# A change to a kernel

A Trainium2 kernel in raw Bass for eight cores. Each change is traced through the code before it is run; then its result is given, and at the end why.

## The inputs

From the reference program:

~~~python
kernel_name = 'mk_macaron_d1_jaxref_1024_d0da2c'
~~~

The reference program's inputs, by name, type and shape, before any split over the cores:

~~~text
L0_attn_hidden_states: float32 [8, 4096, 1024]
L0_attn_w_q: float32 [1024, 1024]
L0_attn_w_k: float32 [1024, 1024]
L0_attn_w_v: float32 [1024, 1024]
L0_attn_w_o: float32 [1024, 1024]
L0_attn_gate: float32 [1]
L0_attn_memory: float32 [1024, 1024]
L0_attn_memory_norm: float32 [1024]
L0_ffn_cn_w1: float32 [1024, 1024]
L0_ffn_cn_b1: float32 [1024]
L0_ffn_cn_w2: float32 [1024, 512]
L0_ffn_cn_b2: float32 [512]
L0_ffn_cn_w3: float32 [512, 256]
L0_ffn_cn_b3: float32 [256]
L0_ffn_cn_w4: float32 [256, 1]
L0_ffn_cn_b4: float32 [1]
L0_ffn_gc_w1: float32 [1024, 512]
L0_ffn_gc_b1: float32 [512]
L0_ffn_gc_w2: float32 [512, 256]
L0_ffn_gc_b2: float32 [256]
L0_ffn_gc_w3: float32 [256, 1]
L0_ffn_gc_b3: float32 [1]
L0_ffn_adaptive_range: float32 [1]
~~~

## The kernel

This version passes the check below. Parts that the changes do not touch are left out, as marked.

~~~python
import numpy as np
from contextlib import ExitStack
import concourse.bass as bass
import concourse.mybir as mybir
from concourse.bass_utils import run_bass_kernel_spmd
F32 = mybir.dt.float32
BF16 = mybir.dt.bfloat16
AF = mybir.ActivationFunctionType
ALU = mybir.AluOpType
AX = mybir.AxisListType
D = 1024
SEQ = 4096
DT = 8
T = 512
NB = SEQ // T
NTT = 4
LN_EPS = 1e-5
EPS = 1e-6
P_B1, P_B2, P_B3, P_GB1, P_GB2, P_MN, P_W4, P_GW3 = 0, 8, 12, 14, 18, 20, 28, 30
# ... lines 20 to 23 left out
NG = 24
# ... lines 25 to 33 left out
def qk_key(n):
    return "QK", QK_ORDER[n // 16][n % 16 // 8], n // 16, n % 8
# ... lines 36 to 41 left out
class Signal:
# ... lines 43 to 47 left out
    def up(self, key, by=1):
        self.n += by
        self.counts[key] = self.n
        return self.sem, by
    def at(self, key):
        if self.final:
            return self.sem, self.counts[key]
        return self.sem, self.counts.get(key, 1)
    def now(self):
        return self.sem, self.n
class Banks:
# ... lines 59 to 62 left out
    def take(self, key):
        self.slots[key] = (self.n % 8, self.n // 8)
        self.n += 1
        return self.slots[key]
    def at(self, key):
        if self.final:
            return self.slots[key]
        return self.slots.get(key, (0, 0))
# ... lines 71 to 74 left out
def emit(plan, final):
# ... lines 76 to 78 left out
    def din(name, shape):
        return nc.dram_tensor(name, shape, F32, kind="ExternalInput").ap()
# ... lines 81 to 90 left out
    gw2 = din("gw2", [512, 256])
    packed = din("packed", [128, P_N])
# ... lines 93 to 99 stand in the diff
    def sb(name, shape, dt, off=None):
        n = int(np.prod(shape[1:])) * (4 if dt == F32 else 2)
        if off is None:
            off = top[0]
            top[0] += -(-n // 32) * 32
        return nc.alloc_sbuf_tensor_at(name, shape, dt, offset=off), off
    w1, _ = sb("w1", [128, DT, D], BF16)
    w2, _ = sb("w2", [128, DT, 512], BF16)
    w3, _ = sb("w3", [128, 4, 256], BF16)
    w4r, _ = sb("w4r", [128, 2, 128], BF16)
    gw3r, _ = sb("gw3r", [128, 2, 128], BF16)
    wq_sb, xa = sb("wq_sb", [128, DT, D], BF16)
    wk_sb, _ = sb("wk_sb", [128, DT, D], BF16)
    wvo, _ = sb("wvo", [128, DT, D], BF16)
    wmo, xa3 = sb("wmo", [128, DT, D], BF16)
    spill, _ = sb("spill", [128, 2, DT, T], BF16, xa)
    x0_ring, _ = sb("x0_ring", [128, 8, D], F32, xa + 16384)
    wv_st, _ = sb("wv_st", [128, DT, D], BF16, xa)
    wo_st, _ = sb("wo_st", [128, DT, D], BF16, xa + 16384)
    mem_st, _ = sb("mem_st", [128, DT, D], BF16, xa)
    gw1a, _ = sb("gw1a", [128, DT, 512], BF16, xa3)
    gw2a, _ = sb("gw2a", [128, 4, 256], BF16, xa3 + 8192)
    gw1c, _ = sb("gw1c", [128, DT, 512], BF16, xa + 16384)
    gw2c, _ = sb("gw2c", [128, 4, 256], BF16, xa + 16384 + 8192)
    s_f, sf = sb("s_f", [128, DT, D], F32)
    s_bf, sbf = sb("s_bf", [128, DT, D], BF16)
    u_a, _ = sb("u_a", [128, 2, DT, T], BF16, sf)
    v_a, _ = sb("v_a", [128, 2, DT, T], BF16, sf + 16384)
    u_c, _ = sb("u_c", [128, 2, DT, T], BF16, sf)
    v_c, _ = sb("v_c", [128, 2, DT, T], BF16, sf + 16384)
    p1_a, _ = sb("p1_a", [128, DT, T], BF16, sbf)
    h1_a, _ = sb("h1_a", [128, DT, T], BF16, sbf + 8192)
    p1_c, _ = sb("p1_c", [128, DT, T], BF16, sbf)
    h1_c, _ = sb("h1_c", [128, DT, T], BF16, sbf + 8192)
    xt, _ = sb("xt", [128, 2, DT, T], BF16)
    xr, _ = sb("xr", [128, 4, D], F32)
    xtok, _ = sb("xtok", [128, NTT, D], BF16)
    r0 = top[0]
    top[0] += 40960
    ffn = {}
    for ph in "AC":
        ffn[ph] = dict(
            w1n=sb("w1n_" + ph, [128, 4, D], BF16, r0 if ph == "A" else xa)[0],
# ... lines 143 to 150 stand in the diff
    tq_7, _ = sb("tq_7", [128, NTT, D], F32, sf)
    tq_c, _ = sb("tq_c", [128, NTT, D], F32, xa + 32768)
    ffn["A"].update(u=u_a, v=v_a, p1=p1_a, h1=h1_a)
    ffn["C"].update(u=u_c, v=v_c, p1=p1_c, h1=h1_c)
# ... lines 155 to 167 stand in the diff
    onesz, _ = sb("onesz", [128, 128], BF16)
    pack, _ = sb("pack", [128, P_N], F32)
    ones32, _ = sb("ones32", [128, 128], F32, r0 + 24576)
    iota_a, _ = sb("iota_a", [128, 128], F32, r0 + 28672)
    iota_b, _ = sb("iota_b", [128, 128], F32, r0 + 29696)
    half, _ = sb("half", [128, 2], F32)
    misc, _ = sb("misc", [128, 16], F32)
# ... lines 175 to 179 left out
    bnq, _ = sb("bnq", [128, 2, NTT, 4, 6], F32)
    mv, _ = sb("mv", [128, 2, NTT, 2], F32)
    st_r, _ = sb("st_r", [128, 32], F32)
    st_nm, _ = sb("st_nm", [128, 32], F32)
    st_nmr, _ = sb("st_nmr", [128, 32], F32)
    st_hr, _ = sb("st_hr", [128, 32], F32)
    st_ir, _ = sb("st_ir", [128, 32], F32, r0 + 24064)
    st_q, _ = sb("st_q", [128, 32], F32, r0 + 24192)
    st_mup, _ = sb("st_mup", [128, 32], F32, r0 + 24320)
    tmp, _ = sb("tmp", [128, 12, 4], F32)
    qsum, _ = sb("qsum", [128, NTT, 4], F32)
    ck, _ = sb("ck", [128, 3, NTT], F32, r0 + 24448)
    tk, _ = sb("tk", [128, 2, 8, NTT], F32)
    rlm, _ = sb("rlm", [128, 2, 2, NTT], F32, r0 + 35840)
    macc, _ = sb("macc", [128, DT, NB], F32)
    msum, _ = sb("msum", [128, DT], F32, r0 + 31744)
    m_bf, _ = sb("m_bf", [128, DT], BF16, r0 + 31776)
    h1g, _ = sb("h1g", [128, 4], BF16, r0 + 31808)
    h2g, _ = sb("h2g", [128, 2], BF16, r0 + 31840)
    zacc, _ = sb("zacc", [128, DT], F32, r0 + 35904)
    zf, _ = sb("zf", [128, DT], F32, r0 + 35936)
    assert top[0] <= 229344, top[0]
    ps = nc.alloc_psum_tensor("ps", [128, 8, 512], F32)
    def sem(name):
        return st.enter_context(nc.semaphore(name))
    def sig(name):
        return Signal(sem(name), plan.setdefault(name, {}), final)
    bank_full = [sem(f"bank_full{i}") for i in range(8)]
    bank_free = [sem(f"bank_free{i}") for i in range(8)]
    banks = Banks(plan.setdefault("banks", {}), final)
    const_ld = sig("const_ld")
    x0_ld = [sig(f"x0_ld{i}") for i in range(8)]
    xr_ld = [sig(f"xr_ld{i}") for i in range(4)]
    xr_st = [sig(f"xr_st{i}") for i in range(4)]
# ... lines 214 to 220 stand in the diff
    wv_ld = sig("wv_ld")
    mem_ld = sig("mem_ld")
# ... lines 223 to 227 left out
    misc_ok = sig("misc_ok")
# ... lines 229 to 234 stand in the diff
    pre_ok = sig("pre_ok")
# ... lines 236 to 238 left out
    tok_ok = sig("tok_ok")
    x_ok = sig("x_ok")
    xs_ok = sig("xs_ok")
    tq_ok = sig("tq_ok")
    zinit_ok = sig("zinit_ok")
# ... lines 244 to 251 stand in the diff
    def spread_buffer(ph, b, tt):
# ... lines 253 to 261 left out
    def full_at(key):
        bk, use = banks.at(key)
        return bank_full[bk], use + 1
    def freed_at(key):
        bk, use = banks.at(key)
        return bank_free[bk], use + 1
    def tensor_program(te):
        def take(key):
            bk, use = banks.take(key)
            if use:
                te.wait_ge(bank_free[bk], use)
            return bk
        def transposes(ph, b):
            for bk2 in range(4):
                bk = take(("T", ph, b, bk2))
                dst = ps[:, bk, :].bitcast(BF16)
                for half_ in range(2):
                    dt = 2 * bk2 + half_
                    for tt in range(NTT):
                        if bk2 == 0 and half_ == 0:
                            te.wait_ge(*xn_ok.at((ph, b, tt)))
                        i = te.transpose(out=dst[:, half_ * T + tt * 128:half_ * T + tt * 128 + 128],
                                         in_=xtok[:, tt, dt * 128:(dt + 1) * 128],
                                         identity=idb[:, :])
                i.then_inc(bank_full[bk], 1)
# ... lines 287 to 339 left out
        def gnet(ph, layer):
            g1, g2 = (gw1a, gw2a) if ph == "A" else (gw1c, gw2c)
            bk = take(("G", ph, layer))
            if layer == 1:
                te.wait_ge(*gw_ld.at(ph))
                te.wait_ge(*msum_ok.at(ph))
                for et in range(4):
                    for dt in range(DT):
                        i = te.matmul(out=ps[:, bk, et:et + 1], lhsT=g1[:, dt, et * 128:(et + 1) * 128],
                                      rhs=m_bf[:, dt:dt + 1], start=(dt == 0), stop=(dt == DT - 1),
                                      skip_group_check=True)
            elif layer == 2:
                te.wait_ge(*freed_at(("G", ph, 1)))
                for et in range(2):
                    for kt in range(4):
                        i = te.matmul(out=ps[:, bk, et:et + 1], lhsT=g2[:, kt, et * 128:(et + 1) * 128],
                                      rhs=h1g[:, kt:kt + 1], start=(kt == 0), stop=(kt == 3),
                                      skip_group_check=True)
            else:
                te.wait_ge(*freed_at(("G", ph, 2)))
                for kt in range(2):
                    i = te.matmul(out=ps[:, bk, 0:1], lhsT=gw3r[:, kt, :], rhs=h2g[:, kt:kt + 1],
                                  start=(kt == 0), stop=(kt == 1), skip_group_check=True)
            i.then_inc(bank_full[bk], 1)
# ... lines 364 to 374 left out
        def value_group(b, g):
# ... lines 376 to 386 left out
            i.then_inc(bank_full[bk], 1)
        def qk_group(b, which, et):
            if b == 0 and et == 0:
                te.wait_ge(*wqk_ld["qk".index(which)].at("ld"))
            w_sb = wq_sb if which == "q" else wk_sb
            bk = take(("QK", which, b, et))
            for dt in range(DT):
# ... lines 394 to 408 stand in the diff
            for jt in range(NTT):
                bk = take(("A", b, jt))
                n = T - jt * 128
                for dt in range(DT):
                    i = te.matmul(out=ps[:, bk, 0:n], lhsT=sk[:, dt, jt * 128:(jt + 1) * 128],
                                  rhs=sq[:, dt, jt * 128:T], start=(dt == 0), stop=(dt == DT - 1))
                i.then_inc(bank_full[bk], 1)
# ... lines 416 to 429 stand in the diff
                te.wait_ge(*freed_at(("F", "m", 14)))
                te.wait_ge(*freed_at(("F", "m", 15)))
            if tt == 0 and eh == 0:
                te.wait_ge(*freed_at(("QK", "q", b, DT - 1)))
# ... lines 434 to 439 left out
        def local_out(b, tt, eh):
# ... lines 441 to 449 left out
            for jt in range(tt + 1):
                o = A_OFF[jt] + (tt - jt) * 128
                i = te.matmul(out=ps[:, bk, :], lhsT=a_t[:, o:o + 128],
                              rhs=v_sb[:, jt, eh * T:(eh + 1) * T],
                              start=(b == 0 and jt == 0), stop=(jt == tt))
            i.then_inc(bank_full[bk], 1)
# ... lines 456 to 462 stand in the diff
                              rhs=v_sb[:, jt, eh * T:(eh + 1) * T],
                              start=(jt == 0), stop=(jt == NTT - 1))
            i.then_inc(bank_full[bk], 1)
# ... lines 466 to 473 left out
                    fold_group("v" if b == 2 else "m", g)
# ... lines 475 to 490 stand in the diff
                  start=True, stop=True).then_inc(bank_full[bk], 1)
        for b in range(NB):
            transposes("P", b)
# ... lines 494 to 503 left out
        for layer in (1, 2, 3):
            gnet("A", layer)
        for b in range(NB):
            for k in range(3):
                if b > 0 or k > 0:
# ... lines 509 to 522 stand in the diff
            denominators(b)
# ... lines 524 to 528 left out
            if b < NB - 1:
                for g in range(16):
# ... lines 531 to 537 stand in the diff
    def scalar_program(s):
        def normalize(ph, b, tt):
# ... lines 540 to 549 stand in the diff
                src, scale, bias = x0_ring[:, i % 8, :], st_r[:, i:i + 1], st_nmr[:, i:i + 1]
            elif ph == "A":
                s.wait_ge(*x_ok.at((ph, i)))
# ... lines 553 to 577 stand in the diff
        def k_group(ph, b, g):
            et = g // 3
            if g % 3 != 0:
                return
            bk, use = banks.at(("UV", ph, b, g))
            if et >= 2:
                s.wait_ge(*freed_at(("UV", ph, b, g - 4)))
            elif b > 0:
                s.wait_ge(*freed_at(("UV", ph, b - 1, NG + g - 4)))
            s.wait_ge(bank_full[bk], use + 1)
            s.activation(out=ffn[ph]["kt"][:, et % 2, :], in_=ps[:, bk, :],
                         func=AF.Copy).then_inc(bank_free[bk], 1)
# ... lines 590 to 603 left out
        def gelu1(ph, b, k, p):
# ... lines 605 to 610 left out
            if p == 0 and ph == "C" and b == 0 and k == 0:
                s.wait_ge(*full_at(("PL", NB - 1, 3, 1)))
# ... lines 613 to 620 stand in the diff
                s.activation(out=ffn[ph]["h2"][:, et, :], in_=ps[:, bk, :], func=AF.Gelu,
                             bias=pack[:, P_B2 + et:P_B2 + et + 1]).then_inc(bank_free[bk], 1)
        def gelu3(ph, b, k):
            for et in range(2):
                bk, use = banks.at(("L3", ph, b, k, et))
                s.wait_ge(bank_full[bk], use + 1)
                s.activation(out=ffn[ph]["h3"][:, et, :], in_=ps[:, bk, :], func=AF.Gelu,
                             bias=pack[:, P_B3 + et:P_B3 + et + 1]).then_inc(bank_free[bk], 1)
# ... lines 629 to 635 left out
        def gnet(ph, layer):
            bk, use = banks.at(("G", ph, layer))
            s.wait_ge(bank_full[bk], use + 1)
            if layer == 1:
                for et in range(4):
                    i = s.activation(out=h1g[:, et:et + 1], in_=ps[:, bk, et:et + 1], func=AF.Gelu,
                                     bias=pack[:, P_GB1 + et:P_GB1 + et + 1])
            elif layer == 2:
                for et in range(2):
                    i = s.activation(out=h2g[:, et:et + 1], in_=ps[:, bk, et:et + 1], func=AF.Gelu,
                                     bias=pack[:, P_GB2 + et:P_GB2 + et + 1])
            else:
                i = s.activation(out=gtan[ph], in_=ps[:, bk, 0:1], func=AF.Tanh, scale=0.5,
                                 bias=gb3h)
            i.then_inc(bank_free[bk], 1)
        def fold_group(which, g):
# ... lines 652 to 655 left out
            dst = wvo if which == "v" else wmo
# ... lines 657 to 672 left out
        def cycle(ph, b, k):
# ... lines 674 to 683 left out
            if ph == "A" and b > 1 and k == 0:
# ... lines 685 to 692 stand in the diff
            gelu3(ph, b, k)
# ... lines 694 to 704 stand in the diff
                spread(ph, b - 1, 3)
                if ph == "A":
                    normalize("A", b - 1, 2)
        def elu(b, which, et):
            n = qk_index(which, b, et)
# ... lines 710 to 726 stand in the diff
            s.activation(out=s_bf[:, dt, eh * T:(eh + 1) * T], in_=s_f[:, dt, eh * T:(eh + 1) * T],
                         func=AF.Copy).then_inc(*sbf_ok.up((b, g)))
        nc.scalar.preload_act_table_set("gelu_and_others")
        s.wait_ge(*const_ld.at("pack"))
        s.activation(out=tg, in_=pack[:, P_GATE:P_GATE + 1], func=AF.Tanh,
                     scale=0.5).then_inc(*gate_ok.up("gate"))
# ... lines 733 to 756 left out
        normalize("A", NB - 2, 3)
# ... lines 758 to 764 stand in the diff
                for et in range(DT):
                    elu(b, which, et)
                if b == 0 and which == "k":
                    for tt in range(NTT):
# ... lines 769 to 784 stand in the diff
            for k in range(3):
                cycle("C", b, k)
        for tt in range(NTT):
            spread("C", NB - 1, tt)
    def vector_program(v):
        def step(i):
            i.then_inc(*dve_seq.up(dve_seq.n))
            v.wait_ge(*dve_seq.now())
        def statistics(ph, b, tt):
            if tt == 0 and b >= 2:
                v.wait_ge(*stat2_ok.at((ph, b - 2)))
            elif tt == 0 and ph == "B":
                v.wait_ge(*stat2_ok.at(("P", NB - 2 + b)))
            if ph == "P":
                v.wait_ge(*x0_ld[(4 * b + tt) % 8].at(4 * b + tt))
                src = x0_ring[:, (4 * b + tt) % 8, :]
            else:
                v.wait_ge(*freed_at(("PL", b, tt, 1)))
                src = xr[:, tt, :]
            for q in range(4):
                i = v.bn_stats(out=bnq[:, b % 2, tt, q, :], in_=src[:, q * 256:(q + 1) * 256])
            step(i)
            v.bn_aggr(out=mv[:, b % 2, tt, :],
                      in_=bnq[:, b % 2, tt, :, :]).then_inc(*bn_ok.up((ph, b, tt)))
# ... lines 809 to 826 stand in the diff
                i.then_inc(bank_free[bk], 1)
        def uv_group(ph, b, g):
# ... lines 829 to 834 left out
            v.wait_ge(bank_full[bk], use + 1)
# ... lines 836 to 840 left out
            else:
                v.tensor_tensor(out=ffn[ph]["v"][:, b % 2, et, :], in0=ps[:, bk, :],
                                in1=ffn[ph]["kt"][:, et % 2, :],
                                op=ALU.add).then_inc(bank_free[bk], 1)
        def feature_sums(ph, b):
            if ph == "A" and b < 2:
                v.wait_ge(*freed_at(("T", "P", b, 1)))
                v.wait_ge(*freed_at(("T", "P", b, 3)))
            else:
                v.wait_ge(*xt_ld[b % 2].at((ph, b)))
# ... lines 851 to 857 stand in the diff
                            op=ALU.add).then_inc(*xs_ok.up((ph, b)))
        def prepare_w1(ph):
# ... lines 860 to 862 left out
            else:
                v.wait_ge(*freed_at(("QK", "q", NB - 1, DT - 1)))
# ... lines 865 to 869 left out
            if ph == "A":
                step(i)
                v.tensor_tensor(out=w1[:, 4:6, :], in0=w1[:, 4:6, :], in1=w1[:, 0:2, :],
                                op=ALU.subtract)
# ... lines 874 to 882 stand in the diff
        def coupling_offset(ph):
            v.wait_ge(*freed_at(("G", ph, 3)))
            v.tensor_scalar(out=c0[ph], in0=gtan[ph], scalar1=ar7, scalar2=0.1, op0=ALU.mult,
                            op1=ALU.add).then_inc(*c0_ok.up(ph))
            v.wait_ge(*c0_ok.at(ph))
        def token_couplings(ph, b):
            v.wait_ge(*freed_at(("L4", ph, b, 2)))
            if b > 0:
                v.wait_ge(*tok_ok.at((ph, b - 1)))
# ... lines 892 to 936 left out
        def fold_group(which, g):
# ... lines 938 to 941 left out
            dst = wvo if which == "v" else wmo
# ... lines 943 to 968 left out
        def elu(b, which, et):
# ... lines 970 to 974 left out
            if which == "q":
                v.scalar_tensor_tensor(out=sq[:, et, :], in0=ps[:, bk, :], scalar=1.0,
                                       in1=ebuf[:, n % 2, :], op0=ALU.add,
# ... lines 978 to 1002 stand in the diff
                v.wait_ge(bank_full[bk], use + 1)
                v.tensor_tensor(out=a_t[:, A_OFF[jt]:A_OFF[jt] + n], in0=ps[:, bk, 0:n],
                                in1=mask[:, 0:n], op=ALU.mult).then_inc(bank_free[bk], 1)
            if b == 0:
                for tt in range(NTT):
# ... lines 1008 to 1022 stand in the diff
            step(v.tensor_scalar(out=rlm[:, 0, 1, :], in0=rlm[:, 1, 1, :], scalar1=gact,
# ... lines 1024 to 1026 left out
            if b < NB - 1:
                if b == 0:
# ... lines 1029 to 1037 stand in the diff
                    x = xr[:, tt, eh * T:(eh + 1) * T]
                    bk, use = banks.at(("PM", b, tt, eh))
                    v.wait_ge(bank_full[bk], use + 1)
                    v.scalar_tensor_tensor(out=x, in0=ps[:, bk, :], scalar=rlm[:, 0, 1, tt:tt + 1],
                                           in1=x, op0=ALU.mult, op1=ALU.add).then_inc(bank_free[bk], 1)
                    v.wait_ge(bank_free[bk], use + 1)
                    bk, use = banks.at(("PL", b, tt, eh))
                    v.wait_ge(bank_full[bk], use + 1)
# ... lines 1046 to 1082 left out
        bk, use = banks.at(("ACTIVE",))
# ... lines 1084 to 1111 left out
                    cycle("A", b, k)
        token_couplings("A", NB - 1)
# ... lines 1114 to 1131 stand in the diff
            combine("C", NB - 1, tt)
    def gpsimd_program(g):
        def step(i):
            i.then_inc(*pool_seq.up(pool_seq.n))
            g.wait_ge(*pool_seq.now())
        def tt_(o, a, b, op):
            step(g.tensor_tensor(out=o, in0=a, in1=b, op=op))
        def ts_(o, a, s1, s2, op0, op1=None):
            if op1 is None:
                step(g.tensor_scalar(out=o, in0=a, scalar1=s1, scalar2=None, op0=op0))
            else:
                step(g.tensor_scalar(out=o, in0=a, scalar1=s1, scalar2=s2, op0=op0, op1=op1))
        def statistics(ph, b):
            c = slice(4 * b, 4 * b + 4)
            mean, var = mv[:, b % 2, :, 0], mv[:, b % 2, :, 1]
            t0, t1, t2 = tmp[:, 0, :], tmp[:, 1, :], tmp[:, 2, :]
            g.wait_ge(*bn_ok.at((ph, b, NTT - 1)))
            ts_(t0, var, LN_EPS, None, ALU.add)
            tt_(st_r[:, c], t0, half[:, 0:1].broadcast_to([128, 4]), ALU.pow)
            ts_(st_nm[:, c], mean, -1.0, None, ALU.mult)
# ... lines 1152 to 1170 stand in the diff
            t = [tmp[:, i, :] for i in range(12)]
            g.wait_ge(*ctr_ok.at((ph, b)))
            g.wait_ge(*c0_ok.at(ph))
            if b > 1:
                g.wait_ge(*x_ok.at((ph, 4 * (b - 2) + 3)))
                if ph == "A":
                    g.wait_ge(*xn_ok.at((ph, b - 2, 3)))
# ... lines 1178 to 1210 left out
            g.tensor_scalar(out=o[7], in0=o[0], scalar1=1.0, scalar2=None,
                            op0=ALU.mult).then_inc(*tok_ok.up((ph, b)))
        def store_tile(ph, b, tt):
            dst = {"A": x1_d, "B": x2_d, "C": out}[ph]
            i = 4 * b + tt
# ... lines 1216 to 1232 stand in the diff
                            in_=src[t * 128:(t + 1) * 128, :]).then_inc(*signal.up(key, 16))
        g.iota(iota_a[:, :], [[1, 128]], channel_multiplier=0,
# ... lines 1235 to 1240 left out
        g.memset(qsum[:, :, :], 0.0).then_inc(*iota_ok.up("iota"))
# ... lines 1242 to 1245 left out
        statistics("P", 1)
        load(gw1a, gw1, DT, gw_ld, "A", 512)
        load(gw2a, gw2, 4, gw_ld, "A", 256)
# ... lines 1249 to 1256 stand in the diff
        g.wait_ge(*spill_st[1].at(NB - 1))
        load(wv_st, wv, DT, wv_ld, "ld", D)
        for b in range(1, NB + 1):
# ... lines 1260 to 1265 stand in the diff
                load(mem_st, memT, DT, mem_ld, "ld", D)
            if b == 5:
# ... lines 1268 to 1270 left out
            if b == 6:
# ... lines 1272 to 1288 stand in the diff
                store_tile("C", b - 1, 3)
            for tt in range(3 if b < NB - 1 else NTT):
                store_tile("C", b, tt)
        for tt in range(NTT):
            g.wait_ge(*xr_st[tt].at(xr_item("C", 4 * (NB - 1) + tt)))
    def sync_program(q):
# ... lines 1295 to 1306 left out
        def load_xt(ph, b):
            src = {"A": xn1_d, "B": xn2_d, "C": xn3_d}[ph]
            n = xt_item(ph, b) - 2
            if n < NB:
                q.wait_ge(*freed_at(("UV", "A", n, NG - 1)))
            elif n < 2 * NB:
                q.wait_ge(*freed_at(("QK", QK_ORDER[n - NB][1], n - NB, DT - 1)))
            else:
# ... lines 1315 to 1327 stand in the diff
                q.wait_ge(*xn_ok.at(("P", (i - 8) // 4, i % 4)))
            q.dma_start(out=x0_ring[:, i % 8, :],
                        in_=hs[i * 128:(i + 1) * 128, :]).then_inc(*x0_ld[i % 8].up(i, 16))
        load_tiles("A", 0)
        load_xt("A", 2)
        load_xt("A", 3)
        for b in range(1, NB):
            if b + 3 < NB:
                load_xt("A", b + 3)
            elif b < NB - 1:
                load_xt("B", b + 3 - NB)
# ... lines 1339 to 1344 stand in the diff
                load_xt("C", b + 2 - NB)
        load_tiles("C", 0)
# ... lines 1347 to 1350 left out
            load_tiles("C", b)
# ... lines 1352 to 1397 left out
~~~

## The check

Each version is built for the chip and then run in the instruction-level simulator with its race detector on. The run must end, and the outputs must be finite and agree with the reference within bounds. A version can fail by a data race, a semaphore race, a deadlock, NaN or inf, wrong values, a read of memory that it has not written, or a refusal by the build. The simulator fills memory that was never written with NaN and refuses most reads of bytes that still belong to an earlier tile. The race detector takes semaphore waits and drains, with what follows from them, as order. Queue order serves between TensorE's matmuls and transposes, except in the row-tile case below; on another engine it does not order a compute instruction's write after an earlier compute instruction's read, whatever the distance. It also counts as data races, when nothing orders them, two engines on one PSUM bank and 32-partition quadrant, reads included; two matmuls from different row tiles of one tiling mode into one bank and quadrant; and two Pool instructions in which different Q7 cores both read or both write the same 16 partitions, the cores being counted from each operand's start partition. A wait on an engine's compute instruction covers its earlier compute instructions. Most reads of SBUF or PSUM bytes last written under another tensor's name are refused, padding included.

## Change 1, to the kernel above

~~~diff
--- before.py
+++ after.py
@@ -93,7 +93,8 @@
     out = nc.dram_tensor("out", [SEQ, D], F32, kind="ExternalOutput").ap()
     xn1_d = nc.dram_tensor("xn1_d", [NB, 128, DT, T], BF16, kind="Internal").ap()
     xn2_d = nc.dram_tensor("xn2_d", [NB, T, D], BF16, kind="Internal").ap()
-    xn3_d = nc.dram_tensor("xn3_d", [NB, 128, DT, T], BF16, kind="Internal").ap()
+    xn3_d = nc.dram_tensor("xn3_d", [NB, T, D], BF16, kind="Internal").ap()
+    sk_d = nc.dram_tensor("sk_d", [NB - 1, D, T], BF16, kind="Internal").ap()
     x1_d = nc.dram_tensor("x1_d", [SEQ, D], F32, kind="Internal").ap()
     x2_d = nc.dram_tensor("x2_d", [SEQ, D], F32, kind="Internal").ap()
     top = [1152]
@@ -143,8 +144,8 @@
             h2=sb("h2_" + ph, [128, 4, T], BF16, r0 + 16384)[0],
             h3=sb("h3_" + ph, [128, 2, T], BF16, r0 + 20480)[0],
             ctr=sb("ctr_" + ph, [128, 12, 32], F32, r0 + 22528)[0],
-            kt=sb("kt_" + ph, [128, 2, T], F32, r0 + 32768)[0],
-            xs=sb("xs_" + ph, [128, 4, T], BF16, r0 + 36864)[0],
+            kt=sb("kt_" + ph, [128, 2, T], F32, r0 + 32768 if ph == "A" else xa + 8192)[0],
+            xs=sb("xs_" + ph, [128, 4, T], BF16, r0 + 36864 if ph == "A" else xa + 12288)[0],
             cbf=sb("cbf_" + ph, [128, T], BF16, r0 + 30720)[0],
             th=sb("th_" + ph, [128, 3, T], F32, r0 + 24576)[0])
     tq_a, _ = sb("tq_a", [128, 2, D], F32, r0 + 8192)
@@ -155,13 +156,10 @@
     v_sb, _ = sb("v_sb", [128, NTT, D], BF16, r0)
     skt, _ = sb("skt", [128, NTT, D], BF16, r0 + 8192)
     sk, _ = sb("sk", [128, DT, T], BF16, r0 + 16384)
-    stage3, _ = sb("stage3", [128, DT, T], BF16, r0 + 16384)
     sq, _ = sb("sq", [128, DT, T], BF16, r0 + 24576)
     a_t, _ = sb("a_t", [128, 1280], BF16, r0 + 32768)
     ebuf, _ = sb("ebuf", [128, 2, T], BF16, r0 + 36864)
-    den_sb, _ = sb("den_sb", [128, T], F32, r0 + 36864)
-    zmn, _ = sb("zmn", [128, DT, 128], BF16, r0 + 38912)
-    dtr, _ = sb("dtr", [128, NTT, 32], F32, r0 + 35328)
+    zmn, _ = sb("zmn", [128, DT, 2], BF16, r0 + 38912)
     A_OFF = [0, 512, 896, 1152]
     idb, _ = sb("idb", [128, 128], BF16)
     mask, _ = sb("mask", [128, T], BF16)
@@ -214,7 +212,9 @@
     xt_ld = [sig(f"xt_ld{i}") for i in range(2)]
     spill_st = [sig(f"spill_st{i}") for i in range(2)]
     xn2_st = [sig(f"xn2_st{i}") for i in range(4)]
-    xn_st = sig("xn_st")
+    xn3_st = [sig(f"xn3_st{i}") for i in range(4)]
+    sk_st = sig("sk_st")
+    skt_ld = sig("skt_ld")
     w1_ld = sig("w1_ld")
     w2_ld = sig("w2_ld")
     gw_ld = sig("gw_ld")
@@ -229,6 +229,7 @@
     bn_ok = sig("bn_ok")
     stat_ok = sig("stat_ok")
     stat2_ok = sig("stat2_ok")
+    nrm_ok = sig("nrm_ok")
     xn_ok = sig("xn_ok")
     w1n_ok = sig("w1n_ok")
     mul_ok = sig("mul_ok")
@@ -244,8 +245,6 @@
     msum_ok = sig("msum_ok")
     c0_ok = sig("c0_ok")
     e_ok = sig("e_ok")
-    den_ok = sig("den_ok")
-    dtr_ok = sig("dtr_ok")
     rlm_ok = sig("rlm_ok")
     zmn_ok = sig("zmn_ok")
     sbf_ok = sig("sbf_ok")
@@ -394,15 +393,16 @@
                 i = te.matmul(out=ps[:, bk, :], lhsT=w_sb[:, dt, et * 128:(et + 1) * 128],
                               rhs=xt[:, b % 2, dt, :], start=(dt == 0), stop=(dt == DT - 1))
             i.then_inc(bank_full[bk], 1)
-        def sk_transposes(b):
-            te.wait_ge(*freed_at(("QK", "k", b, DT - 1)))
-            for tt in range(NTT):
-                bk = take(("ST", b, tt))
-                dst = ps[:, bk, :].bitcast(BF16)
-                for dt in range(DT):
-                    i = te.transpose(out=dst[:, dt * 128:(dt + 1) * 128],
-                                     in_=sk[:, dt, tt * 128:(tt + 1) * 128], identity=idb[:, :])
-                i.then_inc(bank_full[bk], 1)
+        def token_sums(b):
+            bk = take(("M", b))
+            for dt in range(DT):
+                for tt in range(NTT):
+                    if dt == 0:
+                        te.wait_ge(*xn_ok.at(("B", b, tt)))
+                    i = te.matmul(out=ps[:, bk, dt:dt + 1], lhsT=xtok[:, tt, dt * 128:(dt + 1) * 128],
+                                  rhs=onesz[:, 0:1], start=(tt == 0), stop=(tt == NTT - 1),
+                                  skip_group_check=True)
+            i.then_inc(bank_full[bk], 1)
         def scores(b):
             te.wait_ge(*freed_at(("QK", "q", b, DT - 1)))
             te.wait_ge(*freed_at(("QK", "k", b, DT - 1)))
@@ -416,14 +416,16 @@
         def denominators(b):
             bk = take(("D", b))
             te.wait_ge(*zmn_ok.at(b))
-            for dt in range(DT):
-                te.matmul(out=ps[:, bk, :], lhsT=zmn[:, dt, :], rhs=sq[:, dt, :],
-                          start=(dt == 0), stop=False)
-            for jt in range(NTT):
-                te.wait_ge(*freed_at(("A", b, jt)))
-                n = T - jt * 128
-                i = te.matmul(out=ps[:, bk, jt * 128:T], lhsT=onesz[:, :],
-                              rhs=a_t[:, A_OFF[jt]:A_OFF[jt] + n], start=False, stop=(jt == NTT - 1))
+            for tt in range(NTT):
+                o = ps[:, bk, 2 * tt:2 * tt + 2]
+                for dt in range(DT):
+                    te.matmul(out=o, lhsT=sq[:, dt, tt * 128:(tt + 1) * 128], rhs=zmn[:, dt, :],
+                              start=(dt == 0), stop=False, skip_group_check=True)
+                te.wait_ge(*freed_at(("A", b, tt)))
+                for jt in range(tt + 1):
+                    a = A_OFF[jt] + (tt - jt) * 128
+                    i = te.matmul(out=o, lhsT=a_t[:, a:a + 128], rhs=onesz[:, 0:2], start=False,
+                                  stop=(jt == tt), skip_group_check=True)
             i.then_inc(bank_full[bk], 1)
         def memory_out(b, tt, eh):
             if b == 0 and tt == 0 and eh == 0:
@@ -456,7 +458,7 @@
         def state_group(b, g):
             dt, eh = g // 2, g % 2
             if g == 0:
-                te.wait_ge(*freed_at(("ST", b, NTT - 1)))
+                te.wait_ge(*skt_ld.at(b))
             bk = take(("S", b, g))
             for jt in range(NTT):
                 i = te.matmul(out=ps[:, bk, :], lhsT=skt[:, jt, dt * 128:(dt + 1) * 128],
@@ -475,16 +477,10 @@
         def cycle(ph, b, k):
             layer2(ph, b, k)
             filler(ph, b, k, 0)
-            if ph == "C" and b == 0 and k == 0:
-                gnet("C", 1)
             layer3(ph, b, k)
             filler(ph, b, k, 1)
-            if ph == "C" and b == 0 and k == 0:
-                gnet("C", 2)
             layer4(ph, b, k)
             filler(ph, b, k, 2)
-            if ph == "C" and b == 0 and k == 0:
-                gnet("C", 3)
         bk = take(("ACTIVE",))
         te.wait_ge(*misc_ok.at("mn"))
         te.matmul(out=ps[:, bk, 0:1], lhsT=ones32[:, :], rhs=mnp,
@@ -509,14 +505,12 @@
                     cycle("A", b, k)
         for b in range(NB):
             if b > 0:
-                transposes("B", b - 1)
+                token_sums(b - 1)
                 for g in range(8):
                     value_group(b, g)
             for which in QK_ORDER[b]:
                 for et in range(DT):
                     qk_group(b, which, et)
-            if b < NB - 1:
-                sk_transposes(b)
             scores(b)
             memory_out(b, 0, 0)
             memory_out(b, 0, 1)
@@ -531,7 +525,10 @@
                     state_group(b, g)
         for g in range(NG):
             uv_group("C", 0, g)
-        transposes("B", NB - 1)
+            if g == 11:
+                token_sums(NB - 1)
+            if g in (13, 16, 19):
+                gnet("C", (13, 16, 19).index(g) + 1)
         for b in range(NB):
             for k in range(3):
                 cycle("C", b, k)
@@ -540,10 +537,12 @@
             i = 4 * b + tt
             if ph == "A" and b > 0:
                 s.wait_ge(*xn2_st[tt].at(b - 1))
-            elif ph == "B" and b == 0:
-                s.wait_ge(*xn2_st[tt].at(NB - 1))
+            elif ph == "B":
+                s.wait_ge(*(xn3_st[tt].at(b - 1) if b > 0 else xn2_st[tt].at(NB - 1)))
+                if b > 0 and tt == 0:
+                    s.wait_ge(*full_at(("M", b - 1)))
             elif tt == 0 and (ph, b) != ("P", 0):
-                s.wait_ge(*full_at(("T", ph, b - 1, 3) if b > 0 else ("T", "P", NB - 1, 3)))
+                s.wait_ge(*full_at(("T", "P", b - 1 if ph == "P" else NB - 1, 3)))
             if ph == "P":
                 s.wait_ge(*x0_ld[i % 8].at(i))
                 s.wait_ge(*stat_ok.at((ph, b)))
@@ -553,25 +552,20 @@
                 src, scale, bias = (xr[:, tt, :], tk[:, b % 2, 5, tt:tt + 1],
                                     tk[:, b % 2, 6, tt:tt + 1])
             else:
-                s.wait_ge(*stat_ok.at((ph, b)))
+                s.wait_ge(*nrm_ok.at((b, tt)))
                 src, scale, bias = xr[:, tt, :], st_r[:, i:i + 1], st_nmr[:, i:i + 1]
             s.activation(out=xtok[:, tt, :], in_=src, func=AF.Identity, scale=scale,
                          bias=bias).then_inc(*xn_ok.up((ph, b, tt)))
         def transposed(ph, b):
             if ph == "P" and b >= 4:
                 s.wait_ge(*spill_st[b % 2].at(b - 2))
-            if ph == "B" and b > 0:
-                s.wait_ge(*xn_st.at((ph, b - 1)))
             for bk2 in range(2):
                 bk, use = banks.at(("T", ph, b, bk2))
                 src = ps[:, bk, :].bitcast(BF16)
                 s.wait_ge(bank_full[bk], use + 1)
                 for half_ in range(2):
                     dt = 2 * bk2 + half_
-                    if ph == "P":
-                        dst = xt[:, b, dt, :] if b < 2 else spill[:, b % 2, dt, :]
-                    else:
-                        dst = stage3[:, dt, :]
+                    dst = xt[:, b, dt, :] if b < 2 else spill[:, b % 2, dt, :]
                     i = s.activation(out=dst, in_=src[:, half_ * T:(half_ + 1) * T],
                                      func=AF.Copy, accum_out=macc[:, dt, b:b + 1])
                 i.then_inc(bank_free[bk], 1)
@@ -613,8 +607,6 @@
             s.activation(out=pair(ffn[ph]["h1"], p), in_=src,
                          func=AF.Gelu).then_inc(*h1_ok.up((ph, b, k, p)))
         def gelu2(ph, b, k):
-            if ph == "C" and b == 0 and k == 0:
-                s.wait_ge(*xn_st.at(("B", NB - 1)))
             for et in range(4):
                 bk, use = banks.at(("L2", ph, b, k, et))
                 s.wait_ge(bank_full[bk], use + 1)
@@ -685,8 +677,6 @@
                 normalize("A", b - 2, 3)
             gelu2(ph, b, k)
             filler(ph, b, k, 0)
-            if ph == "C" and b == 0 and k == 0:
-                gnet("C", 1)
             if k == 2 and b + 1 < NB:
                 for p in range(3):
                     gelu1(ph, b + 1, 0, p)
@@ -694,11 +684,7 @@
             filler(ph, b, k, 1)
             if k == 2 and b + 1 < NB:
                 gelu1(ph, b + 1, 0, 3)
-            if ph == "C" and b == 0 and k == 0:
-                gnet("C", 2)
             tanh4(ph, b, k)
-            if ph == "C" and b == 0 and k == 0:
-                gnet("C", 3)
             if b > 0 and k < 2:
                 spread(ph, b - 1, 2 * k)
             if b > 0 and k == 2:
@@ -710,17 +696,9 @@
             bk, use = banks.at(("QK", which, b, et))
             if n >= 2:
                 s.wait_ge(*freed_at(qk_key(n - 2)))
-            if b > 0 and n % 16 == 0:
-                s.wait_ge(*dtr_ok.at(b - 1))
             s.wait_ge(bank_full[bk], use + 1)
             s.activation(out=ebuf[:, n % 2, :], in_=ps[:, bk, :],
                          func=AF.Exp).then_inc(*e_ok.up(n))
-        def denominators(b):
-            bk, use = banks.at(("D", b))
-            s.wait_ge(bank_full[bk], use + 1)
-            s.wait_ge(*freed_at(qk_key(16 * b + 15)))
-            s.activation(out=den_sb[:, :], in_=ps[:, bk, :],
-                         func=AF.Copy).then_inc(bank_free[bk], 1)
         def state_group(b, g):
             dt, eh = g // 2, g % 2
             s.wait_ge(*freed_at(("S", b, g)))
@@ -758,7 +736,6 @@
         nc.scalar.preload_act_table_set("exp_and_others")
         for b in range(NB):
             if b > 0:
-                transposed("B", b - 1)
                 for g in range(8):
                     value_group(b, g)
             for which in QK_ORDER[b]:
@@ -769,16 +746,19 @@
                         spread("A", NB - 1, tt)
                     for tt in range(NTT):
                         normalize("A", NB - 1, tt)
-            denominators(b)
             for tt in range(NTT):
+                if b == NB - 1 and tt == NTT - 1:
+                    k_group("C", 0, 0)
+                    k_group("C", 0, 3)
                 normalize("B", b, tt)
             if b < NB - 1:
                 for g in range(16):
                     state_group(b, g)
         nc.scalar.preload_act_table_set("gelu_and_others")
-        for g in range(NG):
+        for g in range(6, NG):
             k_group("C", 0, g)
-        transposed("B", NB - 1)
+            if g in (13, 16, 19):
+                gnet("C", (13, 16, 19).index(g) + 1)
         for p in range(4):
             gelu1("C", 0, 0, p)
         for b in range(NB):
@@ -809,18 +789,13 @@
         def transposed(ph, b):
             if ph == "P" and b >= 4:
                 v.wait_ge(*spill_st[b % 2].at(b - 2))
-            if ph == "B" and b > 0:
-                v.wait_ge(*xn_st.at((ph, b - 1)))
             for bk2 in range(2, 4):
                 bk, use = banks.at(("T", ph, b, bk2))
                 src = ps[:, bk, :].bitcast(BF16)
                 v.wait_ge(bank_full[bk], use + 1)
                 for half_ in range(2):
                     dt = 2 * bk2 + half_
-                    if ph == "P":
-                        dst = xt[:, b, dt, :] if b < 2 else spill[:, b % 2, dt, :]
-                    else:
-                        dst = stage3[:, dt, :]
+                    dst = xt[:, b, dt, :] if b < 2 else spill[:, b % 2, dt, :]
                     i = v.tensor_scalar(out=dst, in0=src[:, half_ * T:(half_ + 1) * T],
                                         scalar1=1.0, scalar2=0.0, op0=ALU.mult, op1=ALU.add,
                                         accum_out=macc[:, dt, b:b + 1])
@@ -851,7 +826,7 @@
             if b > 0:
                 v.wait_ge(*full_at(("UV", ph, b - 1, NG - 3)))
             elif ph == "C":
-                v.wait_ge(*full_at(("D", NB - 1)))
+                v.wait_ge(*full_at(("QK", "q", NB - 1, DT - 1)))
             x, xs = xt[:, b % 2], ffn[ph]["xs"]
             v.tensor_tensor(out=xs[:, 0:2, :], in0=x[:, 0:2, :], in1=x[:, 4:6, :], op=ALU.add)
             v.tensor_tensor(out=xs[:, 2:4, :], in0=x[:, 6:8, :], in1=x[:, 2:4, :],
@@ -874,9 +849,16 @@
                 i = v.tensor_tensor(out=w1[:, 2:4, :], in0=w1[:, 2:4, :], in1=w1[:, 6:8, :],
                                     op=ALU.subtract)
             i.then_inc(*w1n_ok.up(ph))
+        def token_sums(b):
+            bk, use = banks.at(("M", b))
+            v.wait_ge(bank_full[bk], use + 1)
+            v.tensor_copy(out=macc[:, :, b], in_=ps[:, bk, 0:DT]).then_inc(bank_free[bk], 1)
         def mean_of_tokens(ph):
-            v.wait_ge(*freed_at(("T", "P" if ph == "A" else "B", NB - 1, 1)))
-            v.wait_ge(*freed_at(("T", "P" if ph == "A" else "B", NB - 1, 3)))
+            if ph == "A":
+                v.wait_ge(*freed_at(("T", "P", NB - 1, 1)))
+                v.wait_ge(*freed_at(("T", "P", NB - 1, 3)))
+            else:
+                v.wait_ge(*freed_at(("M", NB - 1)))
             step(v.tensor_reduce(out=msum[:, :], in_=macc[:, :, :], axis=AX.X, op=ALU.add))
             v.tensor_scalar(out=m_bf[:, :], in0=msum[:, :], scalar1=1.0 / SEQ, scalar2=None,
                             op0=ALU.mult).then_inc(*msum_ok.up(ph))
@@ -978,25 +960,18 @@
                                        op1=ALU.max).then_inc(bank_free[bk], 1)
             else:
                 if et == 0:
-                    v.wait_ge(*(xn_st.at(("B", b - 1)) if b else tok_ok.at(("A", NB - 1))))
+                    v.wait_ge(*(sk_st.at(b - 1) if b else tok_ok.at(("A", NB - 1))))
                 v.scalar_tensor_tensor(out=sk[:, et, :], in0=ps[:, bk, :], scalar=1.0,
                                        in1=ebuf[:, n % 2, :], op0=ALU.add, op1=ALU.max,
                                        accum_out=zacc[:, et:et + 1]).then_inc(bank_free[bk], 1)
         def attention(b):
             if b == 0:
                 step(v.memset(zmn[:, :, :], 0.0))
-                v.tensor_copy(out=zmn[:, :, 1:128:32],
-                              in_=pack[:, P_MN:P_MN + DT].unsqueeze(2).broadcast_to([128, DT, 4])
-                              ).then_inc(*zmn_ok.up(0))
+                v.tensor_copy(out=zmn[:, :, 1],
+                              in_=pack[:, P_MN:P_MN + DT]).then_inc(*zmn_ok.up(0))
             for which in QK_ORDER[b]:
                 for et in range(DT):
                     elu(b, which, et)
-            if b < NB - 1:
-                for tt in range(NTT):
-                    bk, use = banks.at(("ST", b, tt))
-                    v.wait_ge(bank_full[bk], use + 1)
-                    v.tensor_copy(out=skt[:, tt, :],
-                                  in_=ps[:, bk, :].bitcast(BF16)).then_inc(bank_free[bk], 1)
             for jt in range(NTT):
                 bk, use = banks.at(("A", b, jt))
                 n = T - jt * 128
@@ -1008,15 +983,12 @@
                     combine("A", NB - 1, tt)
             if b == NB - 1:
                 prepare_w1("C")
-            v.wait_ge(*freed_at(("D", b)))
-            for q in range(4):
-                i = v.transpose(out=dtr[32 * q:32 * q + 32, :, :],
-                                in_=den_sb[32 * q:32 * q + 32, :].rearrange(
-                                    "p (a t) -> p a t", t=128)[:, :, 32 * q:32 * q + 32])
-            i.then_inc(*dtr_ok.up(b))
-            v.wait_ge(*dtr_ok.at(b))
-            step(v.tensor_scalar(out=rlm[:, 0, :, :], in0=dtr[:, :, 0:2].rearrange("p t c -> p c t"),
-                                 scalar1=EPS, scalar2=None, op0=ALU.max))
+            bk, use = banks.at(("D", b))
+            v.wait_ge(bank_full[bk], use + 1)
+            v.tensor_scalar(out=rlm[:, 0, :, :],
+                            in0=ps[:, bk, 0:2 * NTT].rearrange("p (t c) -> p c t", c=2),
+                            scalar1=EPS, scalar2=None, op0=ALU.max).then_inc(bank_free[bk], 1)
+            v.wait_ge(bank_free[bk], use + 1)
             step(v.reciprocal(out=rlm[:, 1, :, :], in_=rlm[:, 0, :, :]))
             v.tensor_scalar(out=rlm[:, 0, 0, :], in0=rlm[:, 1, 0, :], scalar1=omg,
                             scalar2=None, op0=ALU.mult)
@@ -1029,9 +1001,7 @@
                     step(v.tensor_copy(out=zf[:, :], in_=zacc[:, :]))
                 else:
                     step(v.tensor_tensor(out=zf[:, :], in0=zf[:, :], in1=zacc[:, :], op=ALU.add))
-                v.tensor_copy(out=zmn[:, :, 0:128:32],
-                              in_=zf[:, :].unsqueeze(2).broadcast_to([128, DT, 4])
-                              ).then_inc(*zmn_ok.up(b + 1))
+                v.tensor_copy(out=zmn[:, :, 0], in_=zf[:, :]).then_inc(*zmn_ok.up(b + 1))
             for tt in range(NTT):
                 v.wait_ge(*xr_ld[tt].at(xr_item("B", 4 * b + tt)))
                 for eh in range(2):
@@ -1114,18 +1084,18 @@
         combine("A", NB - 2, 3)
         for b in range(NB):
             if b > 0:
-                transposed("B", b - 1)
+                token_sums(b - 1)
             attention(b)
         for g in range(NG):
             uv_group("C", 0, g)
+            if g == 11:
+                token_sums(NB - 1)
+                mean_of_tokens("C")
         feature_sums("C", 1)
-        transposed("B", NB - 1)
-        mean_of_tokens("C")
+        coupling_offset("C")
         for b in range(NB):
             for k in range(3):
                 cycle("C", b, k)
-                if b == 0 and k == 0:
-                    coupling_offset("C")
         token_couplings("C", NB - 1)
         combine("C", NB - 2, 3)
         for tt in range(NTT):
@@ -1152,19 +1122,31 @@
             g.tensor_tensor(out=st_nmr[:, c], in0=st_nm[:, c], in1=st_r[:, c],
                             op=ALU.mult).then_inc(*stat_ok.up((ph, b)))
             ts_(st_hr[:, c], st_r[:, c], 0.5, None, ALU.mult)
-            if ph == "P":
-                tt_(st_ir[:, c], t0, half[:, 1:2].broadcast_to([128, 4]), ALU.pow)
-                tt_(t1, var, st_r[:, c], ALU.mult)
-                tt_(st_q[:, c], t1, st_r[:, c], ALU.mult)
-                tt_(qsum[:, :, :], bnq[:, b % 2, :, :, 1], bnq[:, b % 2, :, :, 4], ALU.add)
-                tt_(t0, qsum[:, :, 2], qsum[:, :, 3], ALU.subtract)
-                tt_(t1, qsum[:, :, 1], qsum[:, :, 0], ALU.subtract)
-                tt_(t2, t0, t1, ALU.add)
-                tt_(t0, t2, st_hr[:, c], ALU.mult)
-                ts_(st_mup[:, c], t0, 0.25, None, ALU.mult)
+            tt_(st_ir[:, c], t0, half[:, 1:2].broadcast_to([128, 4]), ALU.pow)
+            tt_(t1, var, st_r[:, c], ALU.mult)
+            tt_(st_q[:, c], t1, st_r[:, c], ALU.mult)
+            tt_(qsum[:, :, :], bnq[:, b % 2, :, :, 1], bnq[:, b % 2, :, :, 4], ALU.add)
+            tt_(t0, qsum[:, :, 2], qsum[:, :, 3], ALU.subtract)
+            tt_(t1, qsum[:, :, 1], qsum[:, :, 0], ALU.subtract)
+            tt_(t2, t0, t1, ALU.add)
+            tt_(t0, t2, st_hr[:, c], ALU.mult)
+            ts_(st_mup[:, c], t0, 0.25, None, ALU.mult)
             g.wait_ge(*stat_ok.at((ph, b)))
             g.tensor_scalar(out=tmp[:, 3, :], in0=st_hr[:, c], scalar1=1.0, scalar2=None,
                             op0=ALU.mult).then_inc(*stat2_ok.up((ph, b)))
+        def tile_statistics(b, tt):
+            n = 4 * b + tt
+            mean, var = mv[:, b % 2, tt, 0:1], mv[:, b % 2, tt, 1:2]
+            g.wait_ge(*bn_ok.at(("B", b, tt)))
+            ts_(tmp[:, 0, 0:1], var, LN_EPS, None, ALU.add)
+            tt_(st_r[:, n:n + 1], tmp[:, 0, 0:1], half[:, 0:1], ALU.pow)
+            ts_(st_nm[:, n:n + 1], mean, -1.0, None, ALU.mult)
+            g.tensor_tensor(out=st_nmr[:, n:n + 1], in0=st_nm[:, n:n + 1], in1=st_r[:, n:n + 1],
+                            op=ALU.mult).then_inc(*nrm_ok.up((b, tt)))
+            i = g.tensor_scalar(out=st_hr[:, n:n + 1], in0=st_r[:, n:n + 1], scalar1=0.5,
+                                scalar2=None, op0=ALU.mult)
+            if tt == NTT - 1:
+                i.then_inc(*stat2_ok.up(("B", b)))
         def couplings(ph, b):
             c = slice(4 * b, 4 * b + 4)
             o = [tk[:, b % 2, i, :] for i in range(8)]
@@ -1216,17 +1198,15 @@
             g.wait_ge(*(freed_at(("PL", b, tt, 1)) if ph == "B" else x_ok.at((ph, i))))
             g.dma_start(out=dst[i * 128:(i + 1) * 128, :],
                         in_=xr[:, tt, :]).then_inc(*xr_st[tt].up(xr_item(ph, i), 16))
-            if ph == "A":
-                g.wait_ge(*xn_ok.at((ph, b, tt)))
-                g.dma_start(out=xn2_d[b, tt * 128:(tt + 1) * 128, :],
-                            in_=xtok[:, tt, :]).then_inc(*xn2_st[tt].up(b, 16))
-        def store_xn(ph, b):
-            g.wait_ge(*freed_at(("T", ph, b, 1)))
-            g.wait_ge(*freed_at(("T", ph, b, 3)))
-            if ph == "P":
-                g.dma_start(out=xn1_d[b], in_=spill[:, b % 2]).then_inc(*spill_st[b % 2].up(b, 16))
-            else:
-                g.dma_start(out=xn3_d[b], in_=stage3[:, :, :]).then_inc(*xn_st.up((ph, b), 16))
+        def store_normalized(ph, b, tt):
+            dst, signal = (xn2_d, xn2_st[tt]) if ph == "A" else (xn3_d, xn3_st[tt])
+            g.wait_ge(*xn_ok.at((ph, b, tt)))
+            g.dma_start(out=dst[b, tt * 128:(tt + 1) * 128, :],
+                        in_=xtok[:, tt, :]).then_inc(*signal.up(b, 16))
+        def store_xn(b):
+            g.wait_ge(*freed_at(("T", "P", b, 1)))
+            g.wait_ge(*freed_at(("T", "P", b, 3)))
+            g.dma_start(out=xn1_d[b], in_=spill[:, b % 2]).then_inc(*spill_st[b % 2].up(b, 16))
         def load(dst, src, n, signal, key, width):
             for t in range(n):
                 g.dma_start(out=dst[:, t, 0:width],
@@ -1249,8 +1229,8 @@
         for b in range(2, NB):
             statistics("P", b)
             if b > 2:
-                store_xn("P", b - 1)
-        store_xn("P", NB - 1)
+                store_xn(b - 1)
+        store_xn(NB - 1)
         g.wait_ge(*xn_ok.at(("P", NB - 1, NTT - 1)))
         load(wo_st, woT, DT, wv_ld, "ld", D)
         g.wait_ge(*spill_st[0].at(NB - 2))
@@ -1260,6 +1240,7 @@
             couplings("A", b - 1)
             if b > 1:
                 store_tile("A", b - 2, 3)
+                store_normalized("A", b - 2, 3)
             if b == 3:
                 g.wait_ge(*freed_at(("F", "v", 14)))
                 g.wait_ge(*freed_at(("F", "v", 15)))
@@ -1272,17 +1253,18 @@
                 load(wk_sb, wkT, DT, wqk_ld[1], "ld", D)
             for tt in range(3 if b < NB else NTT):
                 store_tile("A", b - 1, tt)
-        for b in range(NB):
-            if b > 0:
-                store_xn("B", b - 1)
+                store_normalized("A", b - 1, tt)
+        for b in range(NB):
             if b == NB - 1:
                 g.wait_ge(*freed_at(("QK", "k", NB - 1, DT - 1)))
                 load(gw1c, gw1, DT, gw_ld, "C", 512)
                 load(gw2c, gw2, 4, gw_ld, "C", 256)
             for tt in range(NTT):
+                tile_statistics(b, tt)
                 store_tile("B", b, tt)
-            statistics("B", b)
-        store_xn("B", NB - 1)
+                if tt > 0:
+                    store_normalized("B", b, tt - 1)
+            store_normalized("B", b, NTT - 1)
         for b in range(NB):
             couplings("C", b)
             if b > 0:
@@ -1315,13 +1297,22 @@
                 q.wait_ge(*freed_at(("UV", "C", n - 2 * NB, NG - 1)))
             if ph == "A":
                 q.wait_ge(*spill_st[b % 2].at(b))
-            elif ph == "B":
+            else:
                 for tt in range(NTT):
-                    q.wait_ge(*xn2_st[tt].at(b))
-            else:
-                q.wait_ge(*xn_st.at(("B", b)))
+                    q.wait_ge(*(xn2_st if ph == "B" else xn3_st)[tt].at(b))
             q.dma_start(out=xt[:, b % 2], in_=src[b],
-                        transpose=(ph == "B")).then_inc(*xt_ld[b % 2].up((ph, b), 16))
+                        transpose=(ph != "A")).then_inc(*xt_ld[b % 2].up((ph, b), 16))
+        def transpose_sk(b):
+            q.wait_ge(*freed_at(("QK", "k", b, DT - 1)))
+            q.dma_start(out=sk_d[b].rearrange("(a p) t -> p a t", p=128),
+                        in_=sk[:, :, :]).then_inc(*sk_st.up(b, 16))
+            q.wait_ge(*sk_st.at(b))
+            if b > 0:
+                q.wait_ge(*full_at(("S", b - 1, 15)))
+            else:
+                q.wait_ge(*x_ok.at(("A", 4 * NB - 5)))
+            q.dma_start(out=skt[:, :, :], in_=sk_d[b],
+                        transpose=True).then_inc(*skt_ld.up(b, 16))
         q.dma_start(out=pack[:, :], in_=packed).then_inc(*const_ld.up("pack", 16))
         for i in range(SEQ // 128):
             if i >= 8:
@@ -1339,6 +1330,8 @@
             load_tiles("A", b)
         for b in range(NB):
             load_tiles("B", b)
+            if b < NB - 1:
+                transpose_sk(b)
             if b + 2 < NB:
                 load_xt("B", b + 2)
             else:
~~~

### Trace

Step 1. The hunks, in order.
- DRAM: `xn3_d` becomes [NB, T, D]; `sk_d` [7, 1024, 512] is new.
- SBUF: phase C `kt` and `xs` move to xa+8192 and xa+12288; `stage3`, `den_sb`, `dtr` go; `zmn` shrinks to [128, 8, 2].
- Semaphores: `xn3_st[4]`, `sk_st`, `skt_ld`, `nrm_ok` added; `xn_st`, `den_ok`, `dtr_ok` removed.
- Tensor: `token_sums` (bank "M") replaces the B transposes; `sk_transposes` goes; `denominators` puts tokens on partitions; `gnet("C")` moves among the UV groups.
- Scalar: new waits in `normalize`; den copy gone; two `k_group` calls precede the last normalize.
- Vector: `token_sums`, direct PSUM read of D, `feature_sums` wait changed, `coupling_offset` moved.
- GpSimd: `tile_statistics` per tile, `store_normalized`.
- Sync: `load_xt("C")` transposes; `transpose_sk` is new.

Step 2. Overlaps of the moved C buffers. `w1n_C` takes xa to xa+8192; `kt` is 2·512·4 = 4096 bytes, to 12288; `xs` is 4·512·2 = 4096, to 16384. All lie in `wq_sb` (16384 bytes), and `gw1c` starts at xa+16384. Is `wq_sb` still being read? `xs` waits on `full_at(("QK", "q", NB - 1, DT - 1))`, the last reader of `wq_sb`. `kt` is written after `bank_full` of UV C 0 0, a later matmul. The early `k_group` also no longer hits `rlm` at r0+35840 or `zacc` at r0+35904, which the old `kt` range r0+32768..36864 covered.

Step 3. Can the early `k_group` calls deadlock? Scalar needs UV C 0 0 and 3 before normalize(B,7,3). The tensor queue reaches them after PL(7,3,1), and the banks before them are freed by vector, whose printed code does not wait on that normalize. Then `token_sums(7)` stands after g = 11 and needs xn_ok(B,7,3).
Number the takes UV0..UV11 = 0..11, M = 12, UV12 = 13, UV13 = 14, G1 = 15. UV8 needs UV0 freed and UV11 needs UV3 freed: exactly the two scalar groups already done. M needs UV4 (vector, with kt of et 1). UV13 (14) needs UV6, freed by `k_group(6)` after the normalize. No cycle there.

Step 4. The gnet sequence. G1 waits msum_ok, which vector gives after uv 11 and M(7); kt for et 3 comes from `k_group(9)`, before scalar's gnet 1. Next: UV14 = 16, UV15 = 17 (needs UV9), UV16 = 18, G2 = 19, UV17 = 20 (needs M), UV18 = 21 (needs UV12), UV19 = 22, G3 = 23 (needs G1). Scalar takes 12, gnet 1, 15, gnet 2, 18, gnet 3, the tensor order. `msum`, `m_bf` and `h1g` lie within old `sq`, whose last matmuls precede UV C 0. `coupling_offset` waits for G3, and `c0_ok` guards GpSimd.

Step 5. `token_sums` values. out[m, dt] = Σ xtok[t, dt·128+m], matching macc[m, dt, b]. Each dt group finishes before the next `start=(tt == 0)` clears the bank's bits; the Trainium skill's PSUM page says only bits are cleared, not data. b runs 0..6 in the loop and 7 after g = 11, so all of `macc` is rewritten. `mean_of_tokens("C")` waits freed M(7).
`xtok` overwrite: scalar waits `xn3_st[tt].at(b - 1)` for the DMA and `full_at(("M", b - 1))` for the matmuls; b = 0 waits the last `xn2_st`.

Step 6. `denominators`. Does onesz[:, 0:2] equal [1, 0]? Its setup is left out. The old form fed it as lhsT so that the local sum reached row 0 of each 32 (z) and not row 1 (mn), both read through `dtr[:, :, 0:2]`; column 0 ones and column 1 zeros is what that passing code needs. For tt = 2: a = A_OFF[0]+256, A_OFF[1]+128 = 640, A_OFF[2] = 896, the blocks `local_out` uses. freed A(b,tt) is waited in order, so every jt ≤ tt is ready. Columns 2tt and 2tt+1 form a closed group before the next start. For tt = 3 the columns are 6..7; vector reads 0:8.
The rearrange to [128, 2, 4] puts z at c = 0, mn at c = 1, as before. One PSUM input with SBUF output is legal. The wait on bank_free use+1 orders the reciprocal.

Step 7. `zmn`: the memset covers all 32 bytes, column 1 gets mn, and column 0 stays 0 for b = 0. Rewriting column 0 follows vector's `bank_full` wait on D(b), so the matmul reads are done. It begins at r0+38912, exactly the end of `ebuf`. Dropping the `dtr_ok` wait in `elu` is sound: `den_sb` no longer shares `ebuf`.

Step 8. `transpose_sk`. sk_d[b] row dt·128+p receives sk[p, dt, :]. The transpose takes [1024, 512] to [128, 4, 1024], the same mapping as [512, 1024] to [128, 8, 512] for `xt`, so skt[p, jt, d] = sk_d[d, jt·128+p]. bf16, SBUF destination, SP queue: legal by the DMA page, which forbids two transposing streams in flight; all transposes here are issued from sync, one stream. DRAM read after write: `q.wait_ge(*sk_st.at(b))`.
Overwrite of `skt`: b > 0 waits S(b-1,15). At b = 0 the range r0+8192..16384 equals `tq_a`, and x_ok(A,27) is block 6 tile 3. Does block 7 use `tq_a`? `spread_buffer` is left out; `tq_7` with NTT slots in `sf` is the buffer by that name.
Next write of `sk`: vector waits `sk_st.at(b - 1)`; scores' reads ended before vector's A reads. h2_C over `sk` follows L2 matmuls, after scores(7).

Step 9. Sync order. load_tiles(B,0) depends on stores of A block 7, made during attention(0) without skt. transpose_sk(b) needs QK k b, whose xt was loaded at b-2. load_xt(C,0) at b = 6 needs xn3_st at 0. No cycle. skt_ld(b+1) follows S(b), which follows the wait on skt_ld(b); xn3_st[tt] has one store in flight. No two increments can satisfy one wait.

Step 10. `tile_statistics`. bn_ok(B,b,tt) precedes the mv reads. st_r and st_nm are stepped; `nrm_ok` rides on st_nmr and scalar waits it before its column. The last st_hr carries `stat2_ok`, which covers earlier reads of mv, needed by vector at b+2. couplings C reads st_hr long after later stepped instructions. GpSimd touches no PSUM. The st_ir group runs only for P, as before.
store_normalized lags one tile: stats(7,3) follows store_normalized(7,1), needing normalize(7,1) only; normalize(7,3) then gets its `nrm_ok`.

Step 11. Weighing. No fault appeared. The riskiest new access is the `skt` DMA over `tq_a` and earlier skt reads, closed by `q.wait_ge(*full_at(("S", b - 1, 15)))` and x_ok(A,27). What remains is unseen text: `spread_buffer`, onesz's setup and any leftover use of removed signals. The forecast is a pass.

Verdict before the run: it passes the check (chance of passing: 85 in 100).

### Result

The version passed the check. It also gave the right result on a Trainium2 chip.

## Why change 1 passed

A near version failed with a data race:

~~~text
RaceCondition: Single-core race (core 0)
WRITE(kt_C_86) without proper synchronization with prior op READ(rlm_122) which is DVE instruction #1388, but this WRITE is only synchronized with DVE instructions through #1385.
Prior Instruction I-15961 : DVE TensorScalarPtr out=[dt.float32@xr_72_set+3584:[[4096, 128], [1, 512]]] in=[dt.float32@ps_set+512:[[4096, 128], [1, 512]], dt.float32@rlm_122_set+7:[[16, 128], [1, 1]], dt.float32@xr_72_set+3584:[[4096, 128], [1, 512]]] op0=AluOpType.mult reverse0=False op1=AluOpType.add reverse1=False apply_transpose=False is_tensor_scalar_addr=False is_scalar_tensor_tensor=True is_tensor_tensor_scan=False negate_second_output=False  update:S[bank_free1]++1
[cut]
~~~

From that version to this one:

~~~diff
--- before.py
+++ after.py
@@ -145,6 +145,6 @@
             h3=sb("h3_" + ph, [128, 2, T], BF16, r0 + 20480)[0],
             ctr=sb("ctr_" + ph, [128, 12, 32], F32, r0 + 22528)[0],
-            kt=sb("kt_" + ph, [128, 2, T], F32, r0 + 32768)[0],
-            xs=sb("xs_" + ph, [128, 4, T], BF16, r0 + 36864)[0],
+            kt=sb("kt_" + ph, [128, 2, T], F32, r0 + 32768 if ph == "A" else xa + 8192)[0],
+            xs=sb("xs_" + ph, [128, 4, T], BF16, r0 + 36864 if ph == "A" else xa + 12288)[0],
             cbf=sb("cbf_" + ph, [128, T], BF16, r0 + 30720)[0],
             th=sb("th_" + ph, [128, 3, T], F32, r0 + 24576)[0])
@@ -827,5 +827,5 @@
                 v.wait_ge(*full_at(("UV", ph, b - 1, NG - 3)))
             elif ph == "C":
-                v.wait_ge(*full_at(("D", NB - 1)))
+                v.wait_ge(*full_at(("QK", "q", NB - 1, DT - 1)))
             x, xs = xt[:, b % 2], ffn[ph]["xs"]
             v.tensor_tensor(out=xs[:, 0:2, :], in0=x[:, 0:2, :], in1=x[:, 4:6, :], op=ALU.add)
~~~

The easiest place to break is the early pair of calls `k_group("C", 0, 0)` and `k_group("C", 0, 3)`, which now run before `normalize("B", NB - 1, NTT - 1)`. In the kernel before the change every C `k_group` came after that normalize. There it waited `stat_ok`, which needs `bn_ok` of the last tile, and those statistics wait `freed_at(("PL", b, tt, 1))`. Vector's last `rlm` reads were therefore over.

The near version left `kt` at `r0 + 32768`. Slot 1, written by `k_group("C", 0, 3)` since et = 1, covers r0+34816 to r0+36864. `rlm` is at r0+35840 to r0+35904. Its message names that pair: a write of `kt_C_86` against a read of `rlm_122`, DVE instruction #1388, with order only through #1385. The `xr` offset 3584 gives tt = 3, eh = 1, and the `rlm` offset 7 is `rlm[:, 0, 1, 3]`, the scalar of the PM update, so the reader is the last PM update. Likely the write's order came from an earlier tile's statistics; the message is cut and does not say.

Here `xa + 8192` puts `kt` in `wq_sb`, away from `rlm`. Tensor reads `wq_sb` last in the q groups of block 7, and `s.wait_ge(bank_full[bk], use + 1)` waits on a later matmul. The rule that a wait on an engine's compute instruction covers its earlier compute instructions, from the check's text, orders those reads.

The trace in hindsight. The forecast was right. Step 2 decided it: it moved `kt` off `rlm` and `zacc` and closed the `wq_sb` reads by `bank_full`. Step 11 instead ranked the `skt` DMA as riskiest; the pass shows no race there, and no run shown tests the ranking.

Step 9 has one false phrase, "whose xt was loaded at b-2": for B blocks 0 and 1 the load is in the A loop at b = 5 and 6, by `load_xt("B", b + 3 - NB)`. No cycle follows from that.

Steps 6 and 8 rested on left-out lines, the setup of `onesz` and the body of `spread_buffer`; step 3 also assumed UV4 uses `kt`. The pass settles for this run that the values agree and that nothing deadlocks or races in the simulator. The right result on the chip is a separate fact.

To carry over. When writes are issued ahead of a step that used to order them, check every buffer aliased with their destination, slot by slot in bytes, against the other engine's last readers, and see which semaphore still orders those reads.
